# A change to a kernel

A Trainium2 kernel in Tile for eight cores. Each change is traced through the code before it is run; then its result is given, and at the end why.

## The inputs

From the reference program:

~~~python
kernel_name = 'mk_adaln_d1_jaxref_r8_d61b3a'
_drawn_inputs = setup_float32
def setup_float32(seed: int=0):
    np.random.seed(seed)
    _w = jnp.asarray
    def _L0_attn_setup():
        import jax, jax.numpy as jnp
        import numpy as np
        INFTY_APPROX = 1e+30
        ROTARY_BASE = 10000.0
        ATTN_SCALE = 1.0 / 128.0
        def rope(x):
            T, D = (x.shape[-2], x.shape[-1])
            half = D // 2
            pos = jnp.arange(T, dtype=jnp.float32)[:, None]
            freqs = jnp.power(ROTARY_BASE, -jnp.arange(half, dtype=jnp.float32) / half)[None, :]
            rad = pos * freqs
            cos = jnp.cos(rad).astype(x.dtype)
            sin = jnp.sin(rad).astype(x.dtype)
            even, odd = jnp.split(x, 2, axis=-1)
            r_even = even * cos - odd * sin
            r_odd = even * sin + odd * cos
            return jnp.concatenate([r_even, r_odd], axis=-1)
        key = jax.random.key(0)
        ks = jax.random.split(key, 5)
        B, T, M, H, D = (2, 256, 256, 16, 128)
        stddev = M ** (-0.5)
        return {'x': jax.random.normal(ks[0], (B, T, M), dtype=jnp.float32), 'wq': stddev * jax.random.normal(ks[1], (M, H, D), dtype=jnp.float32), 'wk': stddev * jax.random.normal(ks[2], (M, H, D), dtype=jnp.float32), 'wv': stddev * jax.random.normal(ks[3], (M, H, D), dtype=jnp.float32), 'wo': stddev * jax.random.normal(ks[4], (H, D, M), dtype=jnp.float32)}
    _L0_attn_in = _L0_attn_setup()
    def _L0_ffn_setup():
        import jax, jax.numpy as jnp
        import numpy as np
        B, S, H, E, K, I = (2, 128, 256, 32, 8, 96)
        key = jax.random.key(0)
        ks = jax.random.split(key, 5)
        scaled = lambda k, shp, fan: jax.random.normal(k, shp, jnp.float32) * fan ** (-0.5)
        return {'hidden_states': jax.random.normal(ks[0], (B, S, H), jnp.float32), 'router_w': scaled(ks[1], (E, H), H), 'w_gate': scaled(ks[2], (E, H, I), H), 'w_up': scaled(ks[3], (E, H, I), H), 'w_down': scaled(ks[4], (E, I, H), I)}
    _L0_ffn_in = _L0_ffn_setup()
    _L0_c = _w((lambda *s: np.random.randn(*s).astype(np.float32) * 0.05)(4, 256))
    _L0_wmod = _w((lambda *s: np.random.randn(*s).astype(np.float32) * 0.05)(256, 6 * 256) * 256 ** (-0.5))
    _d = {'L0_attn_x': _L0_attn_in['x'], 'L0_attn_wq': _L0_attn_in['wq'], 'L0_attn_wk': _L0_attn_in['wk'], 'L0_attn_wv': _L0_attn_in['wv'], 'L0_attn_wo': _L0_attn_in['wo'], 'L0_ffn_router_w': _L0_ffn_in['router_w'], 'L0_ffn_w_gate': _L0_ffn_in['w_gate'], 'L0_ffn_w_up': _L0_ffn_in['w_up'], 'L0_ffn_w_down': _L0_ffn_in['w_down'], 'L0_c': _L0_c, 'L0_wmod': _L0_wmod}
    _x0 = _d['L0_attn_x']
    _d['L0_attn_x'] = jax.random.normal(jax.random.fold_in(jax.random.key(0), 1), (4, 512, 256), dtype=_x0.dtype)
    del _x0
    return _d
def setup_float32(seed=0):
    import zlib
    import numpy as np
    out = dict(_drawn_inputs(seed))
    spreads = {}
    factors = {'L0_attn_wq': 7.871, 'L0_attn_wk': 7.798}
    for name, (base, spread) in spreads.items():
        noise = np.random.default_rng([zlib.crc32(name.encode()), seed]).standard_normal(out[name].shape)
        drawn = base * np.exp(spread * noise) if base else spread * noise
        out[name] = jnp.asarray(drawn.astype(out[name].dtype))
    for name, factor in factors.items():
        out[name] = (out[name] * factor).astype(out[name].dtype)
    return out
def setup_inputs():
    return {k: jnp.asarray(v).astype(jnp.bfloat16) for k, v in setup_float32(0).items()}
~~~

## The kernel

This version passes the check below.

~~~python
import numpy as np
import ml_dtypes
import concourse.bass as bass
import concourse.tile as tile
from concourse import mybir
from concourse.libnrt import (
    PhysicalAddress,
    get_dma_mask_from_physical,
    logical_to_physical_core_id,
)
BF = mybir.dt.bfloat16
F32 = mybir.dt.float32
AF = mybir.ActivationFunctionType
OP = mybir.AluOpType
ENG = mybir.EngineType
T, M, D, HL = 512, 256, 128, 8
E, I = 32, 96
NT = E * I // 128
def input_shard_spec():
    ab = ("core_a", "core_b")
    return {
        "L0_attn_x": (ab, None, None),
        "L0_attn_wq": (None, "hbm", None),
        "L0_attn_wk": (None, "hbm", None),
        "L0_attn_wv": (None, "hbm", None),
        "L0_attn_wo": ("hbm", None, None),
        "L0_c": (ab, None),
    }
def rope_tables():
    half = D // 2
    pos = np.arange(T, dtype=np.float32)[None, :]
    fr = np.power(np.float32(10000.0), -np.arange(half, dtype=np.float32) / half)[:, None]
    rad = pos * fr
    c, s = np.cos(rad), np.sin(rad)
    return np.concatenate([c, c], 0), np.concatenate([-s, s], 0)
def peer(arm, rank):
    lg = arm.logical - arm.logical % 8 + rank
    ph = logical_to_physical_core_id(lg, arm.node_id_4, trn_type="TRN2")
    return ph, PhysicalAddress.from_phys(ph)
def pick(mask, taken, n):
    free = mask & ~taken
    bits = [e for e in range(16) if free >> e & 1][:n]
    assert len(bits) == n, (hex(mask), hex(taken))
    return sum(1 << e for e in bits)
def kernel(tc, ins, outs):
    nc = tc.nc
    out = outs[0]
    x, wq, wk, wv = (ins["L0_attn_" + k] for k in ("x", "wq", "wk", "wv"))
    wo = ins["L0_attn_wo"]
    c, wmod, rw = ins["L0_c"], ins["L0_wmod"], ins["L0_ffn_router_w"]
    wg, wu, wd = (ins["L0_ffn_w_" + k] for k in ("gate", "up", "down"))
    cos_np, sin_np = rope_tables()
    cs_dram = nc.inline_tensor(np.stack([cos_np, sin_np], 1).astype(ml_dtypes.bfloat16), "rope_cs")
    id_dram = nc.inline_tensor(np.eye(128).astype(ml_dtypes.bfloat16), "ident_bf")
    wdr_t = [nc.dram_tensor(f"w_bounce{g}", [E, 128], BF) for g in range(2)]
    with (
        tc.sbuf_pool(name="const", bufs=1) as cp,
        tc.sbuf_pool(name="work", bufs=2) as wp,
        tc.sbuf_pool(name="deep", bufs=3) as dp,
        tc.psum_pool(name="ps", bufs=1) as pp,
    ):
        def bank(name, dtype=F32):
            n = 2 if name in ("a", "s", "o") else 1
            return pp.tile([128, 512 if dtype == F32 else 1024], dtype, name=name, bufs=n)
        x_sb = cp.tile([128, 4, M], BF, name="x_sb")
        c_sb = cp.tile([128, 2], BF, name="c_sb")
        wm_sb = cp.tile([128, 2, 6 * M], BF, name="wm_sb")
        ident = cp.tile([128, 128], BF, name="ident")
        wqk_sb = cp.tile([128, 2, 2, HL * D], BF, name="wqk_sb")
        wv_sb = cp.tile([128, 2, HL * D], BF, name="wv_sb")
        cs_sb = cp.tile([128, 2, T], BF, name="cs_sb")
        wo_sb = cp.tile([128, HL, M], BF, name="wo_sb")
        xo_sb = cp.tile([128, 2, M], BF, name="xo_sb")
        rw_sb = cp.tile([32, M], BF, name="rw_sb")
        wg_sb = cp.tile([128, 2, E * I], BF, name="wg_sb")
        wu_sb = cp.tile([128, 2, E * I], BF, name="wu_sb")
        wd_sb = cp.tile([128, NT, M], BF, name="wd_sb")
        xr = x[0, :, :].rearrange("(t p) m -> p t m", p=128)
        wmr = wmod[:, :].rearrange("(k p) n -> p k n", p=128)
        wqr = [w[:, :, :].rearrange("(k p) h d -> p k (h d)", p=128) for w in (wq, wk)]
        wvr = wv[:, :, :].rearrange("(k p) h d -> p k (h d)", p=128)
        wdr = wd[:, :, :].rearrange("e i m -> (e i) m").rearrange("(t p) m -> p t m", p=128)
        def load_wqk(h0, h1):
            for i in range(2):
                nc.sync.dma_start(wqk_sb[:, i, :, h0 * D:h1 * D], wqr[i][:, :, h0 * D:h1 * D])
        def load_expert_in(*pieces):
            for piece in pieces:
                g, which, k = piece // 4, piece // 2 % 2, piece % 2
                w, w_sb = ((wg, wg_sb), (wu, wu_sb))[which]
                nc.sync.dma_start(
                    w_sb[:, k, :].rearrange("p (e i) -> p e i", e=E)[:, g * 8:(g + 1) * 8, :],
                    w[g * 8:(g + 1) * 8, k * 128:(k + 1) * 128, :].rearrange("e p i -> p e i"),
                )
        def late_loads(h):
            if h == 0:
                load_wqk(4, 6)
            elif h == 1:
                load_wqk(6, 8)
                nc.sync.dma_start(wo_sb[:], wo[:, :, :].rearrange("h d m -> d h m"))
            elif h == 2:
                hbm = nc.sync.partition_id() % 2
                for g in range(2):
                    nc.sync.dma_start(xo_sb[:, g, :], x[0, bass.ds(hbm * 128 + g * 256, 128), :])
                nc.sync.dma_start(rw_sb[:], rw[:, :])
                load_expert_in(0)
            elif h < 5:
                load_expert_in(h - 2)
            elif h < 7:
                load_expert_in(2 * h - 7, 2 * h - 6)
            else:
                load_expert_in(*range(7, 12))
        with tc.manual_schedule(engines={ENG.PE, ENG.Activation, ENG.DVE, ENG.Pool, ENG.SP}):
            nc.scalar.preload_act_table_set("natural_log_exp_and_others")
            nc.sync.dma_start(x_sb[:, 0:2, :], xr[:, 0:2, :])
            nc.sync.dma_start(x_sb[:, 2:4, :], xr[:, 2:4, :])
            nc.sync.dma_start(c_sb[:], c[0, :].rearrange("(k p) -> p k", p=128))
            nc.sync.dma_start(wm_sb[:, :, 0:512], wmr[:, :, 0:512])
            nc.sync.dma_start(ident[:], id_dram[:, :])
            load_wqk(0, 2)
            nc.sync.dma_start(cs_sb[:], cs_dram[:, :, :])
            nc.sync.dma_start(wv_sb[:, :, 0:512], wvr[:, :, 0:512])
            load_wqk(2, 4)
            nc.sync.dma_start(wm_sb[:, :, 512:], wmr[:, :, 512:])
            nc.sync.dma_start(wv_sb[:, :, 512:], wvr[:, :, 512:])
            ones = cp.tile([128, 512], BF, name="ones")
            zeros = cp.tile([128, 128], BF, name="zeros")
            eps = cp.tile([128, 1], F32, name="eps")
            v_sb = cp.tile([128, 4, HL, 132], BF, name="v_sb")
            nc.vector.memset(zeros[:], 0.0)
            nc.vector.memset(ones[:], 1.0)
            nc.vector.memset(eps[:], 1e-5)
            og, og2 = [cp.tile([128, 2, M], BF, name=n) for n in ("og", "og2")]
            gout, gout2 = [cp.tile([128, 2, 8, M], BF, name=n) for n in ("gout", "gout2")]
            part, part2 = [cp.tile([128, 4, M], BF, name=n) for n in ("part", "part2")]
            flags = cp.tile([128, 8, 16], BF, name="flags")
            nc.gpsimd.memset(v_sb[:, :, :, 128:129], 1.0)
            nc.gpsimd.memset(gout[:], 0.0)
            nc.gpsimd.memset(gout2[:], 0.0)
            nc.gpsimd.memset(flags[:], 0.0)
            hv = nc.vector.partition_id() % 2
            with tc.collective(replica_groups=[list(range(8))], shared_outs=[og[:], gout[:], og2[:], gout2[:], flags[:]], sems=9) as cc:
                wacc = [bank("w0"), bank("w1")]
                def clear_wacc(stop):
                    for w in wacc:
                        nc.tensor.matmul(w[:], zeros[:], ones[:], start=True, stop=stop)
                for i in range(5):
                    clear_wacc(i < 4)
                def norm_scale(mv, rs):
                    nc.scalar.activation(rs, mv, AF.Ln, bias=eps[:])
                    nc.scalar.activation(rs, rs, AF.Exp, scale=-0.5)
                sc = cp.tile([128, 2], BF, name="sc")
                ce = cp.tile([128, 2], F32, name="ce")
                st1 = cp.tile([128, 4, 6], F32, name="st1")
                mv1 = cp.tile([128, 4, 2], F32, name="mv1")
                rs1 = cp.tile([128, 4], F32, name="rs1")
                xn = cp.tile([128, 4, M], BF, name="xn")
                modT = cp.tile([128, 8], F32, name="modT")
                hT = cp.tile([128, 2, T], BF, name="hT")
                nc.scalar.activation(ce[:], c_sb[:], AF.Exp, scale=-1.0)
                for g in range(2):
                    gs = slice(2 * g, 2 * g + 2)
                    for t in (2 * g, 2 * g + 1):
                        nc.vector.bn_stats(st1[:, t, :], x_sb[:, t, :])
                        if t == 2:
                            nc.vector.tensor_scalar_add(ce[:], ce[:], 1.0)
                    if g:
                        nc.vector.reciprocal(ce[:], ce[:])
                    for t in (2 * g, 2 * g + 1):
                        nc.vector.bn_aggr(mv1[:, t, :], st1[:, t, :])
                    norm_scale(mv1[:, gs, 1], rs1[:, gs])
                nc.vector.tensor_mul(sc[:], c_sb[:], ce[:])
                mps = bank("a")
                tps = [bank("s", BF) for k in range(2)]
                def keep_warm(n):
                    ps = bank("o")
                    for i in range(n):
                        nc.tensor.matmul(ps[:, 0:512], zeros[:], ones[:], start=True, stop=True)
                for g in range(2):
                    for t in (2 * g, 2 * g + 1):
                        nc.vector.tensor_scalar(xn[:, t, :], x_sb[:, t, :], mv1[:, t, 0:1], rs1[:, t:t + 1],
                                                OP.subtract, OP.mult)
                        for k in range(2):
                            nc.tensor.transpose(tps[k][:, t * 128:(t + 1) * 128],
                                                xn[:, t, k * 128:(k + 1) * 128], ident[:])
                    if g == 0:
                        for j, ch in enumerate((0, 1, 2, 3)):
                            for k in range(2):
                                nc.tensor.matmul(mps[:, j:j + 1], wm_sb[:, k, ch * 128:(ch + 1) * 128],
                                                 sc[:, k:k + 1], start=(k == 0), stop=(k == 1))
                    keep_warm(1 if g == 0 else 4)
                nc.vector.tensor_copy(modT[:, 0:2], mps[:, 0:2])
                nc.vector.tensor_scalar_add(modT[:, 2:4], mps[:, 2:4], 1.0)
                nc.vector.tensor_scalar(hT[:, 0, :], tps[0][:, 0:T], modT[:, 2:3], modT[:, 0:1],
                                        OP.mult, OP.add)
                nc.scalar.activation(hT[:, 1, :], tps[1][:, 0:T], AF.Identity, scale=modT[:, 3:4],
                                     bias=modT[:, 1:2])
                gab = cp.tile([128, 2, M], BF, name="gab")
                rwT = cp.tile([128, 2, E], BF, name="rwT")
                def second_modulation():
                    gps = bank("a")
                    gc = cp.tile([128, 4], F32, name="gc")
                    gs = cp.tile([128, 4], F32, name="gs")
                    dg = cp.tile([128, 4, 128], BF, name="dg")
                    for j, ch in enumerate((4, 5, 10, 11)):
                        for k in range(2):
                            nc.tensor.matmul(gps[:, j:j + 1], wm_sb[:, k, ch * 128:(ch + 1) * 128],
                                             sc[:, k:k + 1], start=(k == 0), stop=(k == 1))
                    nc.vector.tensor_copy(gc[:], gps[:, 0:4])
                    nc.vector.tensor_scalar(gs[:], gc[:], 0.0, 2.0, OP.is_ge, OP.mult)
                    nc.vector.tensor_scalar_sub(gs[:], gs[:], 1.0)
                    nc.vector.tensor_mul(gc[:], gs[:], gc[:])
                    nc.vector.scalar_tensor_tensor(gc[:], gc[:], 0.25, gs[:], OP.max, OP.mult)
                    for j in range(4):
                        nc.vector.tensor_scalar_mul(dg[:, j, :], ident[:], gc[:, j:j + 1])
                    return dg
                def spread_gates(dg):
                    gps2 = bank("a")
                    nc.tensor.matmul(gps2[:], ones[:, 0:128], dg[:].rearrange("p j n -> p (j n)"),
                                     start=True, stop=True)
                    nc.scalar.copy(gab[:].rearrange("p a m -> p (a m)"), gps2[:])
                def router_setup():
                    mps2 = bank("a")
                    for j, ch in enumerate((6, 7, 8, 9)):
                        for k in range(2):
                            nc.tensor.matmul(mps2[:, j:j + 1], wm_sb[:, k, ch * 128:(ch + 1) * 128],
                                             sc[:, k:k + 1], start=(k == 0), stop=(k == 1))
                    nc.vector.tensor_copy(modT[:, 4:6], mps2[:, 0:2])
                    nc.vector.tensor_scalar_add(modT[:, 6:8], mps2[:, 2:4], 1.0)
                    rps = bank("a", BF)
                    for k in range(2):
                        nc.tensor.transpose(rps[:, k * E:(k + 1) * E], rw_sb[:, k * 128:(k + 1) * 128],
                                            ident[0:32, 0:32])
                    nc.vector.tensor_copy(rwT[:].rearrange("p k e -> p (k e)"), rps[:, 0:2 * E])
                qkt, qst = {}, {}
                pss = {}
                def proj_mm(h, i, slot=None):
                    ps = pss["J", h if slot is None else slot, i] = bank("a")
                    for k in range(2):
                        nc.tensor.matmul(ps[:], wqk_sb[:, i, k, bass.ds(h * 128, 128)], hT[:, k, :],
                                         start=(k == 0), stop=(k == 1))
                def proj(h, i, slot=None):
                    proj_mm(h, i, slot)
                    proj_out(h, i, slot)
                def proj_out(h, i, slot=None):
                    slot = h if slot is None else slot
                    if i == 0:
                        qkt[slot] = wp.tile([128, 2, T], BF, name="qk", bufs=3)
                    nc.scalar.copy(qkt[slot][:, i, :], pss.pop(("J", slot, i))[:])
                    if i == 1:
                        qs = qst[slot] = wp.tile([128, 2, T], BF, name="qs", bufs=3)
                        nc.sync.dma_start(qs[0:64, :, :], qkt[slot][64:128, :, :])
                        nc.sync.dma_start(qs[64:128, :, :], qkt[slot][0:64, :, :])
                def rope(h, whole=False):
                    qk, qs = qkt.pop(h), qst.pop(h)
                    qr = wp.tile([128, 2, T], BF, name="qr", bufs=7)
                    t2 = wp.tile([128, 2, T], BF, name="t2")
                    cb, sb = (cs_sb[:, i, :].unsqueeze(1).to_broadcast([128, 2, T]) for i in range(2))
                    nc.vector.tensor_mul(qr[:], qk[:], cb)
                    nc.vector.tensor_mul(t2[:], qs[:], sb)
                    if whole:
                        nc.vector.tensor_add(qr[:], qr[:], t2[:])
                    else:
                        nc.vector.tensor_add(qr[:, 1, :], qr[:, 1, :], t2[:, 1, :])
                    return qr, t2
                def rope_end(qr, t2):
                    nc.gpsimd.tensor_add(qr[:, 0, :], qr[:, 0, :], t2[:, 0, :])
                def values(n, ts):
                    for t in ts:
                        ps = bank("s")
                        for k in range(2):
                            nc.tensor.matmul(ps[:], hT[:, k, t * 128:(t + 1) * 128],
                                             wv_sb[:, k, n * 512:(n + 1) * 512],
                                             start=(k == 0), stop=(k == 1))
                        dst = v_sb[:, t, n * 4:(n + 1) * 4, 0:128]
                        src = ps[:].rearrange("p (h d) -> p h d", h=4)
                        if t % 2 and n == 0:
                            nc.vector.tensor_copy(dst, src)
                        else:
                            nc.scalar.copy(dst, src)
                pts, ons, oTs, qrs = {}, {}, {}, {}
                def score(h, part):
                    s = pss["S", h, part] = bank("s")
                    q, k = qrs[h][0][:, 0, :], qrs[h][0][:, 1, :]
                    for i, (j, t0, t1) in enumerate((((0, 0, 2), (1, 1, 2)), ((0, 2, 4), (1, 2, 4)),
                                                     ((2, 2, 4), (3, 3, 4)))[part]):
                        n = (t1 - t0) * 128
                        nc.tensor.matmul(s[:, i * 256:i * 256 + n], k[:, j * 128:(j + 1) * 128],
                                         q[:, t0 * 128:t1 * 128], start=True, stop=True)
                def expo(h, part):
                    g = part > 0
                    if (h, g) not in pts:
                        pts[h, g] = wp.tile([128, 1024 if g else 512], BF, name=f"pT{int(g)}", bufs=6)
                    n, o = (512 if part == 1 else 384), (512 if part == 2 else 0)
                    nc.scalar.activation(pts[h, g][:, o:o + n], pss.pop(("S", h, part))[:, 0:n], AF.Exp,
                                         scale=1.0 / 128)
                def causal(h, part):
                    o = 512 if part == 2 else 0
                    a = pts[h, part > 0][:, o:o + 512].rearrange("p (a b) -> p a b", a=2)[:, :, 0:128]
                    nc.gpsimd.affine_select(a, a, [[0, 2], [1, 128]], OP.is_ge, 0.0, base=0,
                                            channel_multiplier=-1)
                rall = cp.tile([128, HL, 4], F32, name="rall")
                def attend(h, g):
                    pT = pts.pop((h, g))
                    ps = pss["P", h, g] = bank("o")
                    for t in range(2):
                        for j in range(2 * g + t + 1):
                            b = j * 256 + (t - (j % 2 if j // 2 == g else 0)) * 128
                            nc.tensor.matmul(ps[:, t * 129:(t + 1) * 129], pT[:, b:b + 128],
                                             v_sb[:, j, h, 0:129], start=(j == 0), stop=(j == 2 * g + t))
                def normalize(h, g):
                    on = ons[h, g] = wp.tile([128, 2, D], BF, name="on", bufs=4)
                    v = pss.pop(("P", h, g))[:, 0:258].rearrange("p (t c) -> p t c", c=129)
                    r = rall[:, h, 2 * g:2 * g + 2]
                    nc.vector.reciprocal(r, v[:, :, 128])
                    nc.vector.tensor_mul(on[:], v[:, :, 0:D], r.unsqueeze(2).to_broadcast([128, 2, D]))
                def flip(halves):
                    ps = pss["F", halves] = bank("a", BF)
                    for i, hg in enumerate(halves):
                        on = ons.pop(hg)
                        for t in range(2):
                            nc.tensor.transpose(ps[:, (2 * i + t) * 128:(2 * i + t + 1) * 128], on[:, t, :], ident[:])
                def flip_out(copy, halves):
                    ps = pss.pop(("F", halves))
                    oT = wp.tile([128, T], BF, name="oT", bufs=5)
                    for i, hg in enumerate(halves):
                        oTs[hg] = oT[:, i * 256:(i + 1) * 256]
                    n = 256 * len(halves)
                    copy(oT[:, 0:n], ps[:, 0:n])
                left = [HL, HL]
                def project_out(h, g):
                    oT = oTs.pop((h, g))
                    left[g] -= 1
                    for t in range(2):
                        nc.tensor.matmul(wacc[g][:, t * M:(t + 1) * M], oT[:, t * 128:(t + 1) * 128],
                                         wo_sb[:, h, :], start=False, stop=(left[g] == 0 and t == 1))
                def drain(copy, g, part):
                    copy(part[:, 2 * g:2 * g + 2, :].rearrange("p t m -> p (t m)"), wacc[g][:])
                def scale_wo(n):
                    ws = wo_sb[:, 2 * n:2 * n + 2, :]
                    nc.gpsimd.tensor_mul(ws, ws, gab[:, 0, :].unsqueeze(1).to_broadcast([128, 2, M]))
                LO, HI = 1e-25, 1e25
                cnt16 = cp.tile([128, 16], BF, name="cnt16")
                def sums_in_range():
                    gd = cp.tile([128, HL * 4], F32, name="gd")
                    cnt = cp.tile([128, 1], F32, name="cnt")
                    rv = rall[:].rearrange("p h t -> p (h t)")
                    nc.vector.tensor_scalar(gd[:], rv, LO, None, OP.is_gt)
                    nc.vector.scalar_tensor_tensor(gd[:], rv, HI, gd[:], OP.is_lt, OP.mult, accum_out=cnt[:])
                    nc.vector.tensor_copy(cnt16[:], cnt[:].to_broadcast([128, 16]))
                def load_count():
                    cnt = cp.tile([128, 1], F32, name="cntall")
                    cnb = cp.tile([128, 1], BF, name="cntallb")
                    cnti = cp.tile([1, 1], mybir.dt.int32, name="cnti")
                    nc.vector.reduce_sum(cnt[:], flags[:, :, 0], mybir.AxisListType.X)
                    nc.vector.tensor_copy(cnb[:], cnt[:])
                    ps = bank("s")
                    nc.tensor.matmul(ps[0:1, 0:1], cnb[:], ones[:, 0:1], start=True, stop=True)
                    nc.vector.tensor_copy(cnti[:], ps[0:1, 0:1])
                    return nc.values_load(cnti[0:1, 0:1], min_val=0, max_val=128 * HL * 32)
                def exact_attention():
                    neg = cp.tile([128, 128], BF, name="neg")
                    nc.gpsimd.memset(neg[:], 0.0)
                    nc.gpsimd.affine_select(neg[:], neg[:], [[-1, 128]], OP.is_ge, -1.28e32, base=0,
                                            channel_multiplier=1)
                    wacc[:] = [bank("w0"), bank("w1")]
                    clear_wacc(False)
                    vf = v_sb[:].rearrange("p j h c -> p j (h c)")
                    wf = wo_sb[:].rearrange("p h m -> p (h m)")
                    with tc.For_i(0, HL, 1) as h:
                        for i in range(2):
                            proj(h, i, -1)
                        qr, t2 = rope(-1)
                        rope_end(qr, t2)
                        ob = bank("o")
                        for t in range(4):
                            n = (t + 1) * 128
                            s = bank("s")
                            nc.tensor.matmul(s[:, 0:n], qr[:, 0, t * 128:n], qr[:, 1, 0:n], start=True, stop=False)
                            nc.tensor.matmul(s[:, t * 128:n], ident[:], neg[:], start=False, stop=True)
                            mx = wp.tile([128, 3], F32, name="mx")
                            p = wp.tile([128, T], BF, name="px")
                            nc.vector.reduce_max(mx[:, 0:1], s[:, 0:n], mybir.AxisListType.X)
                            nc.vector.tensor_scalar_mul(mx[:, 0:1], mx[:, 0:1], -1.0 / 128)
                            nc.scalar.activation(p[:, 0:n], s[:, 0:n], AF.Exp, scale=1.0 / 128,
                                                 bias=mx[:, 0:1], accum_out=mx[:, 1:2])
                            nc.vector.reciprocal(mx[:, 2:3], mx[:, 1:2])
                            nc.vector.tensor_scalar_mul(p[:, 0:n], p[:, 0:n], mx[:, 2:3])
                            ft = bank("a", BF)
                            for j in range(t + 1):
                                nc.tensor.transpose(ft[:, j * 128:(j + 1) * 128], p[:, j * 128:(j + 1) * 128],
                                                    ident[:])
                            pf = wp.tile([128, T], BF, name="pf")
                            nc.scalar.copy(pf[:, 0:n], ft[:, 0:n])
                            for j in range(t + 1):
                                nc.tensor.matmul(ob[:, t * 128:n], vf[:, j, bass.ds(h * 132, D)],
                                                 pf[:, j * 128:(j + 1) * 128], start=(j == 0), stop=(j == t))
                        oT = wp.tile([128, T], BF, name="oT", bufs=5)
                        nc.scalar.copy(oT[:], ob[:])
                        for t in range(4):
                            nc.tensor.matmul(wacc[t // 2][:, (t % 2) * M:(t % 2 + 1) * M],
                                             oT[:, t * 128:(t + 1) * 128], wf[:, bass.ds(h * M, M)],
                                             start=False, stop=False)
                    for w in wacc:
                        nc.tensor.matmul(w[:], zeros[:], ones[:], start=False, stop=True)
                def send_part(g, part, og, sem):
                    for arm in tc.SwitchCoreId([ENG.Pool], n=512):
                        r = arm.logical % 8
                        ph, pa = peer(arm, r ^ 1)
                        m = pick(get_dma_mask_from_physical(arm.pa.phys, ph), 0, 16)
                        cc.remote_dma_fused([bass.RemoteDMATransfer(
                            dma_engine_mask=m,
                            srcs=[part[:, 2 * g + (r ^ 1) % 2, :]],
                            dsts=[bass.Dst(og[:, g, :], rid=pa.rid, pnc=pa.pnc, write_sem=sem.sem)],
                            alu_op=bass.HOSTGEN_ALU_COPY)])
                x1 = cp.tile([128, 2, M], F32, name="x1")
                xn2 = cp.tile([128, 2, M], BF, name="xn2")
                h2T = cp.tile([128, 2, 256], BF, name="h2T")
                st2 = cp.tile([128, 2, 6], F32, name="st2")
                mv2 = cp.tile([128, 2, 2], F32, name="mv2")
                rs2 = cp.tile([128, 2], F32, name="rs2")
                mhalf = cp.tile([128, 1], F32, name="mhalf")
                nc.gpsimd.memset(mhalf[:], -0.5)
                def own_part(g, part):
                    nc.vector.tensor_add(x1[:, g, :], xo_sb[:, g, :],
                                         part[:, bass.ds(hv + 2 * g, 1), :].rearrange("p o m -> p (o m)"))
                def add_stats(g, og):
                    nc.vector.tensor_add(x1[:, g, :], x1[:, g, :], og[:, g, :])
                    nc.vector.bn_stats(st2[:, g, :], x1[:, g, :])
                    nc.vector.bn_aggr(mv2[:, g, :], st2[:, g, :])
                def inv_std(g):
                    nc.gpsimd.tensor_scalar_add(rs2[:, g:g + 1], mv2[:, g, 1:2], 1e-5)
                    nc.gpsimd.tensor_tensor(rs2[:, g:g + 1], rs2[:, g:g + 1], mhalf[:], OP.pow)
                def center(g):
                    nc.vector.tensor_scalar(xn2[:, g, :], x1[:, g, :], mv2[:, g, 0:1], rs2[:, g:g + 1],
                                            OP.subtract, OP.mult)
                def hT_flip(g):
                    tp = pss["H", g] = bank("a", BF)
                    for k in range(2):
                        nc.tensor.transpose(tp[:, k * 128:(k + 1) * 128], xn2[:, g, k * 128:(k + 1) * 128], ident[:])
                def hT_out(g):
                    tp, ns = pss.pop(("H", g)), slice(g * 128, (g + 1) * 128)
                    for k in range(2):
                        nc.vector.tensor_scalar(h2T[:, k, ns], tp[:, k * 128:(k + 1) * 128], modT[:, 6 + k:7 + k],
                                                modT[:, 4 + k:5 + k], OP.mult, OP.add)
                lg = cp.tile([128, 2, E], F32, name="lg")
                m8 = cp.tile([128, 2, 8], F32, name="m8")
                ngm = cp.tile([128, 2], F32, name="ngm")
                ex = cp.tile([128, 2, E], F32, name="ex")
                mr = cp.tile([128, 2, E], F32, name="mr")
                sm = cp.tile([128, 2], F32, name="sm")
                wgt = cp.tile([128, 2, E], BF, name="wgt")
                wT = cp.tile([32, 2, 128], BF, name="wT")
                wbc = [cp.tile([128, 3, 8, 128], BF, name=f"wbc{g}") for g in range(2)]
                def logits(t):
                    lps = pss["U", t] = bank("a")
                    for k in range(2):
                        nc.tensor.matmul(lps[:, 0:E], h2T[:, k, t * 128:(t + 1) * 128],
                                         rwT[:, k, :], start=(k == 0), stop=(k == 1))
                def top8(t):
                    nc.vector.tensor_copy(lg[:, t, :], pss.pop(("U", t))[:, 0:E])
                    nc.vector.max(m8[:, t, :], lg[:, t, :])
                    nc.vector.tensor_scalar_mul(ngm[:, t:t + 1], m8[:, t, 0:1], -1.0)
                def route_exp(t):
                    nc.scalar.activation(ex[:, t, :], lg[:, t, :], AF.Exp, bias=ngm[:, t:t + 1])
                    nc.scalar.preload_act_table_set("silu_and_others")
                def route_weights(t):
                    nc.vector.match_replace(mr[:, t, :], m8[:, t, :], lg[:, t, :], -3e38)
                    nc.vector.scalar_tensor_tensor(ex[:, t, :], mr[:, t, :], -2.9e38, ex[:, t, :], OP.is_lt,
                                                   OP.mult, accum_out=sm[:, t:t + 1])
                    nc.vector.reciprocal(sm[:, t:t + 1], sm[:, t:t + 1])
                    nc.vector.tensor_scalar_mul(wgt[:, t, :].rearrange("p (z g) -> p g z", z=4),
                                                ex[:, t, :].rearrange("p (g z) -> p g z", z=4), sm[:, t:t + 1])
                def weights_flip(g):
                    wps = pss["B", g] = bank("a", BF)
                    nc.tensor.transpose(wps[0:32, 0:128], wgt[:, g, :], ident[:])
                def spread_weights(g):
                    nc.vector.tensor_copy(wT[:, g, :], pss.pop(("B", g))[0:32, 0:128])
                    nc.sync.dma_start(wdr_t[g][:, :], wT[:, g, :])
                    for (tt, p0, p1, e0) in ((0, 0, 96, 0), (0, 96, 128, 1), (1, 0, 64, 1), (1, 64, 128, 2),
                                             (2, 0, 32, 2), (2, 32, 128, 3)):
                        nc.sync.dma_start(wbc[g][p0:p1, tt, :, :],
                                          wdr_t[g][e0 * 8:(e0 + 1) * 8, :].partition_broadcast(p1 - p0))
                y = cp.tile([128, 2, M], BF, name="y")
                y2 = cp.tile([128, 2, M], BF, name="y2")
                hm = [[cp.tile([128, 512], BF, name=f"hm{g}_{i}") for i in range(6)] for g in range(2)]
                turn = [0]
                def gate_up(h, i):
                    names = (("s", "s"), ("o", "o"), ("w0", "w1"))[turn[0] % 3]
                    turn[0] += 1
                    gu = pss["Q", h, i] = [bank(n) for n in names]
                    for w_sb, ps in zip((wg_sb, wu_sb), gu):
                        for j in range(4):
                            col = (3 * (4 * (i // 3) + j) + i % 3) * 128
                            for k in range(2):
                                nc.tensor.matmul(ps[:, j * 128:(j + 1) * 128], w_sb[:, k, col:col + 128],
                                                 h2T[:, k, h * 128:(h + 1) * 128], start=(k == 0), stop=(k == 1))
                def silu(h, i):
                    sg = pss["Y", h, i] = dp.tile([128, 512], BF, name="sg")
                    nc.scalar.activation(sg[:], pss["Q", h, i][0][:], AF.Silu)
                def gate(h, i):
                    nc.vector.tensor_mul(hm[h][i][:], pss.pop(("Y", h, i))[:], pss.pop(("Q", h, i))[1][:])
                def weigh(h, i):
                    nc.vector.tensor_mul(hm[h][i][:], hm[h][i][:],
                                         wbc[h][:, i % 3, 4 * (i // 3):4 * (i // 3) + 4, :].rearrange("p j n -> p (j n)"))
                def down(h, i):
                    if i == 0:
                        pss["D", h] = bank("a")
                    for j in range(4):
                        nc.tensor.matmul(pss["D", h][:, 0:M], hm[h][i][:, j * 128:(j + 1) * 128],
                                         wd_sb[:, 3 * (4 * (i // 3) + j) + i % 3, :],
                                         start=(i == 0 and j == 0), stop=(i == 5 and j == 3))
                def result(g, y):
                    tmp = wp.tile([128, M], F32, name="ytmp")
                    nc.vector.tensor_mul(tmp[:], pss.pop(("D", g))[:, 0:M], gab[:, 1, :])
                    nc.vector.tensor_add(y[:, g, :], tmp[:], x1[:, g, :])
                def send_out(g, y, gout, sem, waits):
                    for arm in tc.SwitchCoreId([ENG.Pool], n=512):
                        r = arm.logical % 8
                        ph, pa = peer(arm, 0)
                        m = pick(get_dma_mask_from_physical(arm.pa.phys, ph), 0, 8)
                        cc.remote_dma_fused([bass.RemoteDMATransfer(
                            dma_engine_mask=m,
                            srcs=[y[:, g, :]],
                            dsts=[bass.Dst(gout[:, g, r, :], rid=pa.rid, pnc=pa.pnc, write_sem=sem(r // 4).sem)],
                            alu_op=bass.HOSTGEN_ALU_COPY)])
                        if r == 0:
                            for arrived, inc, dst in waits:
                                cc.wait_inc(arrived, inc, acquire=[dst])
                def store(g, gout):
                    for b in range(4):
                        nc.sync.dma_start(
                            out[b, g * 256:(g + 1) * 256, :].rearrange("(r p) m -> p r m", p=128),
                            gout[:, g, 2 * b:2 * b + 2, :],
                        )
                for i in range(2):
                    proj(0, i)
                late_loads(0)
                values(0, (0, 1))
                proj(1, 0)
                values(0, (2,))
                dg = second_modulation()
                proj(1, 1)
                late_loads(1)
                values(0, (3,))
                qrs[0] = rope(0, True)
                values(1, (0,))
                spread_gates(dg)
                proj(2, 0)
                values(1, (1,))
                proj(2, 1)
                late_loads(2)
                values(1, (2, 3))
                qrs[1] = rope(1, True)
                def send_half(g):
                    send_part(g, part, og, cc.sems[g])
                    cc.wait_inc(cc.sems[g], 16, acquire=[og[:, g, :]])
                    if g == 0:
                        nc.gpsimd.memset(wg_sb[0:1, 0, 24 * I:24 * I + 1], 0.0)
                        load_expert_in(*range(12, 16))
                    else:
                        cc.remote_dma_broadcast_einops(flags[:], cnt16[:], remote_sem=cc.sems[6],
                                                       repeat="R p f -> S p R f")
                        cc.wait_inc(cc.sems[6], 16, acquire=[flags[:]])
                def add_stats_load(g):
                    add_stats(g, og)
                    if g == 1:
                        nc.vector.tensor_copy(wd_sb[0:1, 0, 0:1], x1[0:1, 1, 0:1])
                        for n in range(2):
                            nc.sync.dma_start(wd_sb[:, n * 12:(n + 1) * 12, :], wdr[:, n * 12:(n + 1) * 12, :])
                def project_in_out(h, i):
                    proj_out(h, i)
                    if i == 1:
                        late_loads(h)
                def rope_start(h):
                    qrs[h] = rope(h)
                def send_result(g):
                    sems = cc.sems[2 + 2 * g:4 + 2 * g]
                    send_out(g, y, gout, lambda b: sems[b],
                             [(sems[b], 32, gout[:, g, 4 * b:4 * b + 4, :]) for b in range(2)])
                    store(g, gout)
                def flip_copy(*halves):
                    flip_out(nc.vector.tensor_copy if (HL - 1, 1) in halves else nc.scalar.copy, halves)
                steps = {
                    "J": proj_mm, "JE": project_in_out, "R": rope_start, "E": lambda h: rope_end(*qrs[h]),
                    "S": score, "X": expo, "L": causal, "P": attend, "N": normalize,
                    "F": lambda *halves: flip(halves), "Z": flip_copy, "W": project_out, "G": scale_wo,
                    "RS": router_setup, "CN": sums_in_range,
                    "DR": lambda g: drain(nc.scalar.copy, g, part), "SD": send_half,
                    "OP": lambda g: own_part(g, part), "NA": add_stats_load, "NB": inv_std, "NC": center,
                    "H": hT_flip, "HE": hT_out, "U": logits, "UA": top8, "UX": route_exp, "UB": route_weights,
                    "B": weights_flip, "BE": spread_weights,
                    "Q": gate_up, "Y": silu, "M": gate, "C": weigh, "D": down,
                    "FA": lambda g: result(g, y), "FS": send_result,
                }
                order = (
                    "R2 J30 G0 J31 JE30 S02 G1 JE31 J40 X02 J41 JE40 E2 S12 JE41 S00 J50 X12 J51 L02 JE50 L12 S10 "
                    "JE51 G2 R3 X00 X10 J60 L00 L10 J61 JE60 R4 E3 S01 JE61 J70 X01 J71 G3 JE70 R5 S11 S20 JE71 P01 "
                    "E4 X11 P00 RS X20 S30 N00 S22 X30 E5 R6 X22 S40 X40 S32 L20 X32 S50 L30 X50 S42 R7 L40 X42 S52 "
                    "E6 X52 S21 X21 S31 L50 N01 X31 S60 E7 X60 P11 P10 N11 F0001 L60 S70 L22 Z0001 S62 N10 P20 L32 "
                    "X70 W00 N20 L42 X62 P30 L70 F1011 N30 P40 L52 Z1011 F20 S72 L62 N40 P50 Z20 F30 X72 W10 N50 P60 "
                    "Z30 F40 L72 W20 N60 Z40 P70 F50 W30 N70 Z50 F60 W40 Z60 F70 W50 Z70 W60 W70 S41 DR0 S51 P21 "
                    "X41 SD0 OP0 P31 X51 N21 S61 N31 S71 X61 P41 X71 P51 N41 F21 F31 N51 W01 Z21 Z31 P61 NA0 P71 F41 "
                    "F51 W11 Z41 N61 Z51 W21 NB0 W31 N71 F61 W41 Z61 W51 NC0 F71 W61 CN H0 Z71 HE0 W71 DR1 U0 Q00 "
                    "UA0 SD1 OP1 UX0 Q01 UB0 Y00 B0 Q02 BE0 Y01 M00 Y02 M01 Q03 NA1 Q04 Y03 M02 NB1 M03 Q05 Y04 NC1 "
                    "M04 H1 Y05 HE1 M05 U1 Q10 UA1 UX1 Q11 C00 C01 C02 Q12 C03 Y10 UB1 C04 B1 BE1 C05 D00 Y11 M10 D01 "
                    "Y12 M11 Q13 M12 Q14 Y13 M13 Q15 Y14 M14 D02 Y15 D03 M15 D04 D05 C10 C11 D10 C12 D11 C13 C14 D12 "
                    "C15 FA0 D13 D14 FS0 D15 FA1 FS1 "
                )
                for word in order.split():
                    kind = word.rstrip("0123456789")
                    args = [int(d) for d in word[len(kind):]]
                    if kind in "FZ":
                        args = list(zip(args[0::2], args[1::2]))
                    steps[kind](*args)
                in_range = load_count()
                with tc.If(in_range < 128 * HL * 32, preferred_fallthrough_block=False):
                    exact_attention()
                    for g in range(2):
                        drain(nc.scalar.copy, g, part2)
                        send_part(g, part2, og2, cc.sems[7])
                    cc.wait_inc(cc.sems[7], 32, acquire=[og2[:]])
                    for g in range(2):
                        own_part(g, part2)
                        add_stats(g, og2)
                        for step in (inv_std, center, hT_flip, hT_out, logits, top8, route_exp, route_weights,
                                     weights_flip, spread_weights):
                            step(g)
                        for i in range(6):
                            for step in (gate_up, silu, gate, weigh, down):
                                step(g, i)
                        result(g, y2)
                        send_out(g, y2, gout2, lambda b: cc.sems[8], [(cc.sems[8], 128, gout2[:])] if g else [])
                    for g in range(2):
                        store(g, gout2)
~~~

## The check

Each version is built for the chip and then run in the instruction-level simulator with its race detector on. The run must end, and the outputs must be finite and agree with the reference within bounds. A version can fail by a data race, a semaphore race, a deadlock, NaN or inf, wrong values, a read of memory that it has not written, or a refusal by the build. The simulator fills memory that was never written with NaN and refuses most reads of bytes that still belong to an earlier tile. Tile gives a tile its slot at its first write; tiles of one tag take their slots in the order in which the code first writes them, while other ready work may be reordered; a deadlock over slots is found when the kernel is built.

## Change 1, to the kernel above

~~~diff
--- before.py
+++ after.py
@@ -98,9 +98,6 @@
                 load_wqk(6, 8)
                 nc.sync.dma_start(wo_sb[:], wo[:, :, :].rearrange("h d m -> d h m"))
             elif h == 2:
-                hbm = nc.sync.partition_id() % 2
-                for g in range(2):
-                    nc.sync.dma_start(xo_sb[:, g, :], x[0, bass.ds(hbm * 128 + g * 256, 128), :])
                 nc.sync.dma_start(rw_sb[:], rw[:, :])
                 load_expert_in(0)
             elif h < 5:
@@ -108,6 +105,9 @@
             elif h < 7:
                 load_expert_in(2 * h - 7, 2 * h - 6)
             else:
+                hbm = nc.sync.partition_id() % 2
+                for g in range(2):
+                    nc.sync.dma_start(xo_sb[:, g, :], x[0, bass.ds(hbm * 128 + g * 256, 128), :])
                 load_expert_in(*range(7, 12))
         with tc.manual_schedule(engines={ENG.PE, ENG.Activation, ENG.DVE, ENG.Pool, ENG.SP}):
             nc.scalar.preload_act_table_set("natural_log_exp_and_others")
@@ -244,15 +244,15 @@
                 def proj_out(h, i, slot=None):
                     slot = h if slot is None else slot
                     if i == 0:
-                        qkt[slot] = wp.tile([128, 2, T], BF, name="qk", bufs=3)
+                        qkt[slot] = wp.tile([128, 2, T], BF, name="qk", bufs=4)
                     nc.scalar.copy(qkt[slot][:, i, :], pss.pop(("J", slot, i))[:])
                     if i == 1:
-                        qs = qst[slot] = wp.tile([128, 2, T], BF, name="qs", bufs=3)
+                        qs = qst[slot] = wp.tile([128, 2, T], BF, name="qs", bufs=4)
                         nc.sync.dma_start(qs[0:64, :, :], qkt[slot][64:128, :, :])
                         nc.sync.dma_start(qs[64:128, :, :], qkt[slot][0:64, :, :])
                 def rope(h, whole=False):
                     qk, qs = qkt.pop(h), qst.pop(h)
-                    qr = wp.tile([128, 2, T], BF, name="qr", bufs=7)
+                    qr = wp.tile([128, 2, T], BF, name="qr", bufs=5)
                     t2 = wp.tile([128, 2, T], BF, name="t2")
                     cb, sb = (cs_sb[:, i, :].unsqueeze(1).to_broadcast([128, 2, T]) for i in range(2))
                     nc.vector.tensor_mul(qr[:], qk[:], cb)
@@ -289,7 +289,7 @@
                 def expo(h, part):
                     g = part > 0
                     if (h, g) not in pts:
-                        pts[h, g] = wp.tile([128, 1024 if g else 512], BF, name=f"pT{int(g)}", bufs=6)
+                        pts[h, g] = wp.tile([128, 1024 if g else 512], BF, name=f"pT{int(g)}", bufs=6 if g else 3)
                     n, o = (512 if part == 1 else 384), (512 if part == 2 else 0)
                     nc.scalar.activation(pts[h, g][:, o:o + n], pss.pop(("S", h, part))[:, 0:n], AF.Exp,
                                          scale=1.0 / 128)
@@ -308,7 +308,7 @@
                             nc.tensor.matmul(ps[:, t * 129:(t + 1) * 129], pT[:, b:b + 128],
                                              v_sb[:, j, h, 0:129], start=(j == 0), stop=(j == 2 * g + t))
                 def normalize(h, g):
-                    on = ons[h, g] = wp.tile([128, 2, D], BF, name="on", bufs=4)
+                    on = ons[h, g] = wp.tile([128, 2, D], BF, name="on", bufs=6)
                     v = pss.pop(("P", h, g))[:, 0:258].rearrange("p (t c) -> p t c", c=129)
                     r = rall[:, h, 2 * g:2 * g + 2]
                     nc.vector.reciprocal(r, v[:, :, 128])
@@ -321,7 +321,7 @@
                             nc.tensor.transpose(ps[:, (2 * i + t) * 128:(2 * i + t + 1) * 128], on[:, t, :], ident[:])
                 def flip_out(copy, halves):
                     ps = pss.pop(("F", halves))
-                    oT = wp.tile([128, T], BF, name="oT", bufs=5)
+                    oT = wp.tile([128, T], BF, name="oT", bufs=4)
                     for i, hg in enumerate(halves):
                         oTs[hg] = oT[:, i * 256:(i + 1) * 256]
                     n = 256 * len(halves)
@@ -337,7 +337,7 @@
                     copy(part[:, 2 * g:2 * g + 2, :].rearrange("p t m -> p (t m)"), wacc[g][:])
                 def scale_wo(n):
                     ws = wo_sb[:, 2 * n:2 * n + 2, :]
-                    nc.gpsimd.tensor_mul(ws, ws, gab[:, 0, :].unsqueeze(1).to_broadcast([128, 2, M]))
+                    nc.vector.tensor_mul(ws, ws, gab[:, 0, :].unsqueeze(1).to_broadcast([128, 2, M]))
                 LO, HI = 1e-25, 1e25
                 cnt16 = cp.tile([128, 16], BF, name="cnt16")
                 def sums_in_range():
@@ -394,7 +394,7 @@
                             for j in range(t + 1):
                                 nc.tensor.matmul(ob[:, t * 128:n], vf[:, j, bass.ds(h * 132, D)],
                                                  pf[:, j * 128:(j + 1) * 128], start=(j == 0), stop=(j == t))
-                        oT = wp.tile([128, T], BF, name="oT", bufs=5)
+                        oT = wp.tile([128, T], BF, name="oT", bufs=4)
                         nc.scalar.copy(oT[:], ob[:])
                         for t in range(4):
                             nc.tensor.matmul(wacc[t // 2][:, (t % 2) * M:(t % 2 + 1) * M],
@@ -572,7 +572,7 @@
                     if i == 1:
                         late_loads(h)
                 def rope_start(h):
-                    qrs[h] = rope(h)
+                    qrs[h] = rope(h, h in ())
                 def send_result(g):
                     sems = cc.sems[2 + 2 * g:4 + 2 * g]
                     send_out(g, y, gout, lambda b: sems[b],
@@ -593,18 +593,18 @@
                     "FA": lambda g: result(g, y), "FS": send_result,
                 }
                 order = (
-                    "R2 J30 G0 J31 JE30 S02 G1 JE31 J40 X02 J41 JE40 E2 S12 JE41 S00 J50 X12 J51 L02 JE50 L12 S10 "
-                    "JE51 G2 R3 X00 X10 J60 L00 L10 J61 JE60 R4 E3 S01 JE61 J70 X01 J71 G3 JE70 R5 S11 S20 JE71 P01 "
-                    "E4 X11 P00 RS X20 S30 N00 S22 X30 E5 R6 X22 S40 X40 S32 L20 X32 S50 L30 X50 S42 R7 L40 X42 S52 "
-                    "E6 X52 S21 X21 S31 L50 N01 X31 S60 E7 X60 P11 P10 N11 F0001 L60 S70 L22 Z0001 S62 N10 P20 L32 "
-                    "X70 W00 N20 L42 X62 P30 L70 F1011 N30 P40 L52 Z1011 F20 S72 L62 N40 P50 Z20 F30 X72 W10 N50 P60 "
-                    "Z30 F40 L72 W20 N60 Z40 P70 F50 W30 N70 Z50 F60 W40 Z60 F70 W50 Z70 W60 W70 S41 DR0 S51 P21 "
-                    "X41 SD0 OP0 P31 X51 N21 S61 N31 S71 X61 P41 X71 P51 N41 F21 F31 N51 W01 Z21 Z31 P61 NA0 P71 F41 "
-                    "F51 W11 Z41 N61 Z51 W21 NB0 W31 N71 F61 W41 Z61 W51 NC0 F71 W61 CN H0 Z71 HE0 W71 DR1 U0 Q00 "
-                    "UA0 SD1 OP1 UX0 Q01 UB0 Y00 B0 Q02 BE0 Y01 M00 Y02 M01 Q03 NA1 Q04 Y03 M02 NB1 M03 Q05 Y04 NC1 "
-                    "M04 H1 Y05 HE1 M05 U1 Q10 UA1 UX1 Q11 C00 C01 C02 Q12 C03 Y10 UB1 C04 B1 BE1 C05 D00 Y11 M10 D01 "
-                    "Y12 M11 Q13 M12 Q14 Y13 M13 Q15 Y14 M14 D02 Y15 D03 M15 D04 D05 C10 C11 D10 C12 D11 C13 C14 D12 "
-                    "C15 FA0 D13 D14 FS0 D15 FA1 FS1 "
+                    "J30 J31 JE30 S02 JE31 S00 J40 R2 X02 J41 X00 L02 JE40 S01 L00 S10 JE41 J50 G0 E2 X01 G1 J51 JE50 "
+                    "G2 P01 G3 JE51 S20 N01 P00 X10 J60 X20 N00 L10 J61 JE60 L20 R3 P10 JE61 J70 J71 JE70 P20 R4 JE71 "
+                    "E3 F0001 S12 Z0001 S22 RS X12 W00 X22 W01 R5 L12 S30 S32 E4 X30 X32 S11 S21 X11 L30 N10 E5 X21 "
+                    "S40 R6 P30 X40 F10 S42 Z10 S31 L40 X42 W10 L22 X31 S50 L32 R7 X50 S52 E6 X52 S41 X41 S51 L50 N20 "
+                    "X51 S60 E7 X60 N30 P40 S62 S61 N40 X62 L60 P50 X61 L42 N50 S70 P60 L52 X70 S72 N60 L62 P11 X72 "
+                    "L70 S71 N11 L72 P21 X71 F20 N21 P70 Z20 F30 Z30 F40 N70 W20 Z40 F50 W30 Z50 F60 W40 Z60 F70 "
+                    "W50 Z70 W60 W70 P31 DR0 P41 N31 SD0 F11 F21 OP0 Z11 P51 Z21 N41 F31 W11 Z31 N51 P61 F41 P71 "
+                    "N61 Z41 F51 W21 N71 Z51 F61 W31 Z61 NA0 W41 F71 W51 W61 Z71 NB0 CN W71 DR1 NC0 SD1 OP1 H0 "
+                    "HE0 U0 Q00 UA0 UX0 Q01 UB0 Y00 B0 Q02 NA1 Y01 BE0 M00 NB1 Y02 M01 Q03 NC1 M02 H1 Y03 Q04 HE1 M03 "
+                    "U1 Q05 Y04 UA1 M04 Q10 Y05 UX1 M05 Q11 Q12 Y10 UB1 C00 B1 BE1 D00 C01 C02 D01 Y11 C03 M10 D02 "
+                    "Y12 D03 M11 Q13 M12 C04 C05 Q14 Y13 M13 Q15 Y14 M14 D04 Y15 D05 M15 FA0 C10 FS0 C11 D10 C12 D11 "
+                    "C13 C14 D12 C15 D13 D14 D15 FA1 FS1 "
                 )
                 for word in order.split():
                     kind = word.rstrip("0123456789")
~~~

### Trace

1. Hunks in order.
 - `late_loads`: the `xo_sb` loads and `hbm` move from `h == 2` to the last branch (h = 7).
 - `proj_out`: tags `qk` and `qs` go 3 -> 4.
 - `rope`: tag `qr` goes 7 -> 5.
 - `expo`: tag `pT0` goes 6 -> 3, `pT1` stays 6.
 - `normalize`: `on` goes 4 -> 6.
 - `flip_out` and `exact_attention`: `oT` goes 5 -> 4, in both places.
 - `scale_wo`: moves from Pool to DVE.
 - `rope_start`: passes `h in ()`.
 - `order`: rewritten. It touches PSUM tags a, s, o (2 banks each), w0, w1 and every rotating tag outside `exact_attention`.

2. Space. Bytes per partition: qk +2048, qs +2048, qr -4096, pT0 -3072, on +1024, oT -1024. The net is -3072, so SBUF shrinks. PSUM is unchanged at 2+2+2+1+1 = 8 banks.

3. `xo_sb`. Is it written before its first read? `JE71` calls `late_loads(7)` in the second row of `order`; the first reader is `own_part(0, part)` at `OP0`, in the seventh. Tile sees write, then read. `h in ()` is False, so `rope(h)` behaves as before and the E words still finish the q half.

4. Word inventory. J and JE cover heads 3..7 with both i. R2..R7 and E2..E7 each occur once. S and X have 24 words each; L, P and N 16 each. F/Z and W cover all 16 halves, with `F0001` carrying two. G0..G3, RS and CN are there. No `pop` meets a missing key.

5. Slot waits. All five engines follow the trace order, so a slot wait is harmless when the release stands earlier in the order. Does every tag meet that?
 - `qr` (5): heads 0..4 fill it at R4. R5 needs head 0: S02, S00, S01 are in row one. R6 needs head 1: its last score is S11, row three, and R6 is in row four. R7 needs head 2: S21, row three. R7 is the tag's last tile in `order`.
 - `qk` (4): head 2 is live at entry. After R2, JE30, JE40, JE50, JE60 hold {3,4,5,6}, exactly 4. R3 comes before JE70, giving {4,5,6,7}. `qs` peaks at 3: JE61 follows R3 and JE71 follows R4.
 - `t2` (2): R3 and R4 are live; E3 precedes R5; E4 and E5 precede R6; R7 makes two.

6. `pT0` (3). First writes are X00, X10, X20. X30 needs P00 (row two), X40 needs P10, X50 needs P20, X60 needs P30 (row four), X70 needs P40 (earlier in row five). All are earlier.
 `pT1` (6): X02, X12, X22, X32, X42, X52 fill it. X62 needs P01, row two. X72 needs P11, and the text reads `P11 X72`. Closed by one word.

7. `on` (6). F0001 and F10 empty it. N20, N30, N40, N50, N60, N11 reach 6. The next is `F20 N21`, so it falls to 5 and returns to 6. Then F30, F40 precede N70 (5). Later N31 makes 3 and the rest stay lower.
 `oT` (4): Z20, Z30, W20, Z40, W30 stay at 2 or below. In the g = 1 half, Z31 then Z41 reach 3, W21 precedes Z51 (3), W31 precedes Z61 (3). The bound holds.

8. PSUM tags.
 - a: each J pair reaches 2 and JE drains it (`J70 J71 JE70 ... JE71`). `RS` comes after Z0001 with none live. `F11 F21` make 2, Z11 and Z21 precede F31. H0/HE0, U0/UA0, B0/BE0, H1/HE1, U1/UA1, B1/BE1 are disjoint; `D00` follows BE1, and FA0 precedes D10.
 - s: S02,S00 | S01,S10 | S20 after X01 | S12,S22 | S30,S32 | S11,S21 | S42,S31 | S62,S61: never above 2.
 - o: P10 and P20 are both live; N10 precedes P30; N20 and N30 precede P40. At the end, P31,P41,N31,P51,N41,N51,P61,P71 stay at 2.

9. Is the masked data complete before each attend? L02 and X01 precede P01. L10 precedes P10, L20 precedes P20. L30 (row three) precedes P30. L12, X11 precede P11; L22, X21 precede P21; L32, X31 precede P31; L42, L52, L62, L72 and X41..X71 precede their P words. Each L follows its own X: for example X32 in row three, L32 in row four. `L00` after `S01` touches no bank, only `pT0`.

10. Each S needs the finished q half. E2 precedes S20; E3 opens row three, before S30; E4 precedes S40; E5 precedes S50; E6 precedes S60; E7 precedes S70. Heads 0 and 1 used `rope(..., True)`.

11. `scale_wo` on DVE. `nc.vector.tensor_mul(ws, ws, gab...)` has SBUF bf16 operands all starting at partition 0, so the different-quadrant condition of the Trainium skill's Vector engine page does not arise. `wo_sb` was loaded by `late_loads(1)` and `gab` was written by `spread_gates`; both stand before `order`. G3 in row two precedes W00 in row three, so every projection uses scaled weights.

12. Projection banks. Does DR0 precede a g = 0 product? W60 and W70 are directly before `P31 DR0`, and W71 precedes DR1. The bank was opened by `clear_wacc`, and all W words use start=False; w0 and w1 are separate banks. By the Trainium skill's PSUM page `first_mm` clears only its own bank, so starts in a, s or o do not touch them.

13. Exchange. SD0 follows DR0; NA0 follows SD0, NB0 follows NA0, NC0 follows NB0. CN follows N71 and precedes SD1, so `cnt16` is complete. No E, L or G is left on Pool behind SD0's `wait_inc`. Each core sends before waiting and the waits on sems 0, 1 and 6 keep their counts. No semaphore line is edited.

14. Expert part. `gate_up` turns: Q03 (s) needs Y00, M00; Q04 (o) needs Y01, M01; Q05 (w) needs Y02, M02; Q10 needs Y03, M03; Q11 needs Y04, M04; Q12 needs Y05, M05; Q13 needs M10; Q14 needs M11; Q15 needs M12. All are earlier, the last by `M11 Q13 M12`. Q02 takes w0/w1 after DR0 and DR1. `sg` (3) peaks at 2. Q10 and U1 follow HE1. C00 follows M00 and BE0; C10 follows M10 and BE1; every D follows its C. `wd_sb` loads are issued at NA1, before D00. FS0 follows FA0, FS1 follows FA1.

15. Rescue branch: `oT` is 4 in both definitions, and slot -1 of `qk` and `qs` starts with those tags empty. The bodies are otherwise unchanged.

16. Weighing: no fault was found. The tightest places are `on` at exactly six and `pT1` for head 7, closed by `F20 N21` and `P11 X72`; the riskiest new access is DVE's in-place write of `wo_sb`, closed by G3 standing before W00. The forecast is a pass, the remaining risk lying in builder behaviour outside the printed lines.

Verdict before the run: it passes the check (chance of passing: 93 in 100).

### Result

The version passed the check.

## Why change 1 passed

A near version deadlocked:

~~~text
concourse.bass_interp.DeadlockException: Deadlock detected!
Tile on_697 (needed by I-699, InstTensorTensor from kernel.py::315) is waiting for a slot of tag 'on' (without tag= or offset=, a tile's tag is its name) of pool 'work' (bufs=4); all of that tag's slots are held by on_646, on_656, on_669, on_681.
Tile o_719 (needed by I-720, InstMatmult from kernel.py::308) is waiting for a slot of tag 'o' (without tag= or offset=, a tile's tag is its name) of pool 'ps' (bufs=2); all of that tag's slots are held by o_687, o_701.
If the tiles on a line above must be live at the same time, raise bufs= for their tag or give some of them another tag.
[cut]
~~~

From that version to this one (the hunks that bear on the fault; 4 others are left out):

~~~diff
--- before.py
+++ after.py
@@ -309,5 +309,5 @@
                                              v_sb[:, j, h, 0:129], start=(j == 0), stop=(j == 2 * g + t))
                 def normalize(h, g):
-                    on = ons[h, g] = wp.tile([128, 2, D], BF, name="on", bufs=4)
+                    on = ons[h, g] = wp.tile([128, 2, D], BF, name="on", bufs=6)
                     v = pss.pop(("P", h, g))[:, 0:258].rearrange("p (t c) -> p t c", c=129)
                     r = rall[:, h, 2 * g:2 * g + 2]
~~~

The tightest place is tag `on`. After `F0001` and `F10`, DVE's order runs `N20`, `N30`, `N40`, `N50`, `N60`, `N11` before `F20` on PE, so six tiles are live. `name="on", bufs=6` holds all six. `F20` then frees one for `N21`.

The near version has the same `order` with `bufs=4`. `N20` to `N50` fill the tag, so the `tensor_mul` of `N60` waits for a slot that only `F20` frees. PE has `P60`, `S72`, `P11`, `S71`, `P21` queued ahead of `F20`. `P60` and `P11` hold both banks of tag `o`, and `P21` needs the bank that `N60` would release.

The message shows exactly this: `on_697`, needed by I-699 (an InstTensorTensor), waits behind four `on` tiles, and `o_719`, needed by matmul I-720, waits behind `o_687` and `o_701`. Matching these ids to `N60` and `P21` comes from counting the words. The rule comes from the printed slot facts and `manual_schedule`: for a waiting tile, the releases of its tag's slots must not all stand, on their engines, behind work that needs the blocked instruction. In straight code like this `order`, peak live tiles within `bufs` is enough but not necessary. By the same trace five slots would break this cycle (not run).

In the old order `F20` stands before `N40` and `F30` before `N50`, so never more than three `on` tiles are live and four slots were enough. The other resized tags keep their releases ahead of their reuse.

On a chip. No chip run of this version is shown, and a pass in the simulator leaves that open.

The trace in hindsight. The forecast was right. Step 7 decided it: its list of `N20` to `N11` gives six live `on` tiles, and `F20 N21` keeps the count at six. Step 8 takes up the other tag of the near cycle, `o`, but does not replay `P60`, `P11` and `P21`. The byte sum in step 2 recounts to -3072, and the slot counts for `qk`, `qs`, `qr`, `pT0`, `pT1` and `oT` recount as written. Step 16 names `on` as a tightest place but does not describe the cycle with `o` that a smaller count would close. The pass settles the doubt about slot waits left to the builder. No step rested on left-out lines.

To carry over. When a manually scheduled order is rewritten together with `bufs` counts, replay each tag's first writes and releases; where live tiles exceed `bufs`, check whether the releasing instruction stands on its engine behind one that needs the blocked work, through a second tag such as `o` here.
